# Three-slot rings for the edge-key and neighbour-row gathers, with the self term added one step later

A Trainium2 kernel in raw Bass, reviewed for correctness before it was run.

## The reference

~~~python
import numpy as np
import jax
import jax.numpy as jnp
def _softmax(x, axis=-1):
    return jax.nn.softmax(x, axis=axis)
def _gelu(x):
    return jax.nn.gelu(x, approximate=True)
def _silu(x):
    return jax.nn.silu(x)
def _sigmoid(x):
    return jax.nn.sigmoid(x)
def _layernorm(x, axis=-1, eps=1e-05):
    m = jnp.mean(x, axis=axis, keepdims=True)
    v = jnp.var(x, axis=axis, keepdims=True)
    return (x - m) / jnp.sqrt(v + eps)
def _scatter_add(tgt, idx, src, axis=0):
    return tgt.at[idx].add(src)
def _segment_sum(src, seg, n):
    return jax.ops.segment_sum(src, seg, n)
kernel_name = 'mk_gnn_ffn_d1_gnn_r8_99539a'
def setup_inputs(seed: int=0):
    np.random.seed(seed)
    _w = jnp.asarray
    def _rec_inputs():
        import jax
        import jax.numpy as jnp
        _gk = jax.random.key(seed)
        x = -0.0002117 + 1 * jax.random.normal(jax.random.fold_in(_gk, 1), (12500, 256), jnp.float32)
        src = jax.random.randint(jax.random.fold_in(_gk, 2), (200000,), 0, 12500, jnp.int32)
        dst = jax.random.randint(jax.random.fold_in(_gk, 3), (200000,), 0, 12500, jnp.int32)
        _o = jnp.argsort(dst, stable=True)
        src = src[_o]
        dst = dst[_o]
        return (x, src, dst)
    x, src, dst = _rec_inputs()
    def _L0_gnn_setup():
        import jax, jax.numpy as jnp
        import numpy as np
        N_NODES = 12500
        N_EDGES = 400000
        IN_FEATS = 256
        OUT_FEATS = 256
        key = jax.random.key(seed)
        k1, k2, k3, k4 = jax.random.split(key, 4)
        x = jax.random.normal(k1, (N_NODES, IN_FEATS), dtype=jnp.float32)
        edge_index = jax.random.randint(k2, (2, N_EDGES), 0, N_NODES, dtype=jnp.int64)
        bound = 1.0 / np.sqrt(2 * IN_FEATS)
        W = jax.random.uniform(k3, (OUT_FEATS, 2 * IN_FEATS), minval=-bound, maxval=bound, dtype=jnp.float32)
        b = jax.random.uniform(k4, (OUT_FEATS,), minval=-bound, maxval=bound, dtype=jnp.float32)
        return {'x': x, 'edge_index': edge_index, 'W': W, 'b': b}
    _L0_gnn_all = _L0_gnn_setup()
    _L0_gnn_in = {k: v for k, v in _L0_gnn_all.items() if k in ('W', 'b')}
    del _L0_gnn_all
    def _L0_ffn_setup():
        import jax, jax.numpy as jnp
        import numpy as np
        NUM_EXPERTS = 8
        TOP_K = 2
        B, S, D = (8, 1024, 256)
        def _moe(tokens, router_w, w1, b1, w2, b2):
            N = tokens.shape[0]
            E = router_w.shape[0]
            logits = tokens.astype(jnp.float32) @ router_w.astype(jnp.float32).T
            probs = jax.nn.softmax(logits, axis=-1)
            rw, re = jax.lax.top_k(probs, TOP_K)
            if TOP_K > 1:
                rw = rw / jnp.maximum(rw.sum(-1, keepdims=True), 1e-12)
            rw = rw.astype(tokens.dtype)
            combine = jnp.zeros((N, E), tokens.dtype).at[jnp.arange(N)[:, None], re].set(rw)
            out = tokens
            for e in range(E):
                h = jax.nn.gelu(tokens @ w1[e] + b1[e], approximate=False)
                y = h @ w2[e] + b2[e]
                out = out + combine[:, e:e + 1] * y
            return out
        key = jax.random.key(seed)
        ks = jax.random.split(key, 4)
        scale = 1.0 / np.sqrt(D).astype(np.float32)
        return {'input_embeddings': jax.random.normal(ks[0], (B, S, D), jnp.float32), 'router_w': jax.random.normal(ks[1], (NUM_EXPERTS, D), jnp.float32) * scale, 'w1': jax.random.normal(ks[2], (NUM_EXPERTS, D, D), jnp.float32) * scale, 'b1': jnp.zeros((NUM_EXPERTS, D), jnp.float32), 'w2': jax.random.normal(ks[3], (NUM_EXPERTS, D, D), jnp.float32) * scale, 'b2': jnp.zeros((NUM_EXPERTS, D), jnp.float32)}
    _L0_ffn_all = _L0_ffn_setup()
    _L0_ffn_in = {k: v for k, v in _L0_ffn_all.items() if k in ('router_w', 'w1', 'b1', 'w2', 'b2')}
    del _L0_ffn_all
    return {'x': x, 'src': src, 'dst': dst, 'L0_gnn_W': _L0_gnn_in['W'], 'L0_gnn_b': _L0_gnn_in['b'], 'L0_ffn_router_w': _L0_ffn_in['router_w'], 'L0_ffn_w1': _L0_ffn_in['w1'], 'L0_ffn_b1': _L0_ffn_in['b1'], 'L0_ffn_w2': _L0_ffn_in['w2'], 'L0_ffn_b2': _L0_ffn_in['b2']}
def reference(x, src, dst, L0_gnn_W, L0_gnn_b, L0_ffn_router_w, L0_ffn_w1, L0_ffn_b1, L0_ffn_w2, L0_ffn_b2):
    import jax
    import jax.numpy as jnp
    def _L0_gnn_ref(x, edge_index, W, b):
        import jax, jax.numpy as jnp
        import numpy as np
        N_NODES = 12500
        N_EDGES = 400000
        IN_FEATS = 256
        OUT_FEATS = 256
        dst, src = (edge_index[0], edge_index[1])
        agg = jnp.zeros_like(x).at[dst].set(x[src])
        h = jnp.concatenate((x, agg), axis=-1)
        return h @ W.T + b
    def _L0_ffn_ref(input_embeddings, router_w, w1, b1, w2, b2):
        import jax, jax.numpy as jnp
        import numpy as np
        NUM_EXPERTS = 8
        TOP_K = 2
        B, S, D = (8, 1024, 256)
        def _moe(tokens, router_w, w1, b1, w2, b2):
            N = tokens.shape[0]
            E = router_w.shape[0]
            logits = tokens.astype(jnp.float32) @ router_w.astype(jnp.float32).T
            probs = jax.nn.softmax(logits, axis=-1)
            rw, re = jax.lax.top_k(probs, TOP_K)
            if TOP_K > 1:
                rw = rw / jnp.maximum(rw.sum(-1, keepdims=True), 1e-12)
            rw = rw.astype(tokens.dtype)
            combine = jnp.zeros((N, E), tokens.dtype).at[jnp.arange(N)[:, None], re].set(rw)
            out = tokens
            for e in range(E):
                h = jax.nn.gelu(tokens @ w1[e] + b1[e], approximate=False)
                y = h @ w2[e] + b2[e]
                out = out + combine[:, e:e + 1] * y
            return out
        b, s, d = input_embeddings.shape
        tokens = input_embeddings.reshape(b * s, d)
        return _moe(tokens, router_w, w1, b1, w2, b2).reshape(b, s, d)
    edge_index = jnp.stack([src, dst])
    x = x + _L0_gnn_ref(_layernorm(x, axis=-1), edge_index, L0_gnn_W, L0_gnn_b)
    x = x + _L0_ffn_ref(_layernorm(x, axis=-1)[None], L0_ffn_router_w, L0_ffn_w1, L0_ffn_b1, L0_ffn_w2, L0_ffn_b2)[0]
    return x
_drawn_inputs = setup_inputs
def setup_inputs(seed=0):
    import zlib
    import numpy as np
    out = dict(_drawn_inputs(seed))
    spreads = {'L0_ffn_b1': (0.0, 0.349), 'L0_ffn_b2': (0.0, 0.1)}
    factors = {}
    for name, (base, spread) in spreads.items():
        noise = np.random.default_rng([zlib.crc32(name.encode()), seed]).standard_normal(out[name].shape)
        drawn = base * np.exp(spread * noise) if base else spread * noise
        out[name] = jnp.asarray(drawn.astype(out[name].dtype))
    for name, factor in factors.items():
        out[name] = (out[name] * factor).astype(out[name].dtype)
    return out
~~~

## The kernel before

This version passed the check below.

Parts that the change does not touch are left out, as marked.

~~~python
import concourse.bass as bass
from concourse import mybir
from concourse.alu_op_type import AluOpType as ALU
from contextlib import ExitStack
P = 128
N = 12500
D = 256
E = 8
EDGES = 200000
T = (N + P - 1) // P
TAIL = N - (T - 1) * P
NP = T * P
CH = 125
NCH = EDGES // CH
GC = 32
NG = NCH // GC
BITS = 7
EXP0 = 16
POW0 = 4 * 6 + 1
KEPT = 70
ND = NG // 2
LAG = 2
IB = ND - LAG
PA = ND + 1
KP, KR = 100, 4
H1, H2 = 4, 25
TP = H1 * H2
assert TP >= T
KEY = 16384
B = 7
NB = T // B
G = E * (E - 1) // 2
NT = (N + G * (P - 1)) // P
AHEAD = 4
NW = (NT + AHEAD - 1) // AHEAD
EBITS = 3
ROW = D + 4
PADID = NP - 1
DEPTH = 8
BLK = 9
PAIRS = T // 2
LBANK = [2, 3, 6, 7]
TBANK = [0, 1, 4, 5]
PBANK = [4, 5, 0, 1, 6, 7]
RG = 28
ROUTED = [(n, min(RG, T - n)) for n in range(0, T, RG)]
PIECES = [(n, B) for n in range(0, T - B, B)] + [(91, 4), (95, 3)]
TURNED = [(n, t, min(2, first + more - t)) for n, (first, more) in enumerate(PIECES) for t in range(first, first + more, 2)]
OB = 7
SCALE = 64.0
EPS = 1e-5
def gathered(n):
    return 16 * sum(PIECES[k][1] for k in range(n % 2, n + 1, 2))
def turned(t):
    return sum(at < t for _, at, _ in TURNED)
class Count:
    def __init__(self, eng, sem):
        self.eng, self.sem, self.base, self.n = eng, sem, 0, 0
    def start(self, base):
        self.base, self.n = base, 0
    def done(self, instruction):
        instruction.then_inc(self.sem, 1)
        self.n += 1
    def settle(self):
        self.eng.wait_ge(self.sem, self.base + self.n)
def gnn_moe(nc, x, src_cols, edge_rows, wg, bg, rw, w1, b1, w2, b2, out):
    f32, f16, bf16, i32, u16, u8 = (mybir.dt.float32, mybir.dt.float16, mybir.dt.bfloat16, mybir.dt.int32, mybir.dt.uint16,
                               mybir.dt.uint8)
    ACT = mybir.ActivationFunctionType
    AX = mybir.AxisListType
    ds = bass.ds
    SIZE = {f32: 4, i32: 4, f16: 2, bf16: 2, u16: 2}
    agg_rows = nc.dram_tensor("agg_rows", [NP + P, D], f32).ap()
    tok_rows = nc.dram_tensor("tok_rows", [NP, ROW], f32).ap()
    key_rows = nc.dram_tensor("key_rows", [NCH, 2 * CH], i32).ap()
    ctx = ExitStack()
    with ctx:
        def sb(name, shape, dt):
            return ctx.enter_context(nc.sbuf_tensor(name, shape, dt))
        def sem(name):
            return ctx.enter_context(nc.semaphore(name))
# ... lines 82 to 94 left out
        eps = sb("eps", [P, 1], f32)
        cid = sb("cid", [P, T], i32)
        nid = sb("nid", [P, T], f32)
        gat = sb("gat", [P, T], i32)
        latest_chunk = sb("latest_chunk", [P, 2, T], f32)
        field_of = sb("field_of", [P, T], i32)
        meta = sb("meta", [P, T, 4], f32)
        std = sb("std", [P, T], f32)
# ... lines 103 to 116 left out
        identg = sb("identg", [64, G, 2], bf16)
        tab = sb("tab", [1, NW], i32)
        pow2 = sb("pow2", [P, NG], i32)
        kcode = sb("kcode", [P, CH], f32)[:, :]
        tri = sb("tri", [P, P], bf16)[:, :]
        ones = sb("ones", [P, P], bf16)[:, :]
# ... lines 123 to 125 left out
        class Arena:
            def __init__(self, base, size):
                self.at, self.base, self.size = 0, base, size
            def take(self, shape, dt):
# ... lines 130 to 136 left out
                if len(names) > 1:
                    a = a.rearrange(f"p ({' '.join(names)}) -> p {' '.join(names)}",
                                    **{k: s for k, s in zip(names, shape[1:])})
                return a
        xs = Arena(big, T * D * 4).take([P, T, D], f32)
        one = Arena(arena, arena_bytes)
        lo7 = one.take([CH, NCH], bf16)
        hi1 = one.take([CH, NCH], bf16)
        hi2 = one.take([CH, NCH], bf16)
        prep = Arena(arena, arena_bytes)
        prep.at = one.at
        srcs = prep.take([CH, NCH], i32)
        part = prep.take([CH, NCH], i32)
        oh_lo = one.take([CH, GC, P, 2], bf16)
        oh_hi = one.take([CH, GC, TP, 2], bf16)
        oh_1 = one.take([CH, GC, H1, 2], bf16)
        oh_2 = one.take([CH, GC, H2, 2], bf16)
        weigh = one.take([CH, GC, H1, 2], bf16)
        iota = one.take([P, P, 2], bf16)
        xn = one.take([P, 2, 2, D], f32)
        xh = one.take([P, 2, 2 * D], f16)
        xl = one.take([P, 2, 2 * D], f16)
        pb = one.take([P, 2, 2 * D], f32)
        wst = one.take([P, 2, 2 * D], f32)
        wgf = wst.rearrange("p k d -> p (k d)")
        onesh = one.take([P, P], f16)
        brow = one.take([P, D], f16)
        bpart = xn[0:1, 0, :, :].rearrange("p a d -> p (a d)").bitcast(f16)[:, 0:3 * D].rearrange("p (n d) -> p n d", d=D)
        brest = pb[0:1, 0, 0:D]
        late = Arena(big, T * D * 4)
        late.at = KEPT * D * 4
        vbuf = late.take([P, NG, T], f32)
        two = Arena(arena, arena_bytes)
        t32 = Arena(arena, arena_bytes).take([P, 2, B, D], f32)
        er = two.take([P, 2, B, 2 * CH], i32)
        found = two.take([P, B, CH], f32)
        wm = two.take([P, B], f32)
        wmi = two.take([P, B], i32)
        wabs = two.take([P, B], f32)
        pg = two.take([P, 2, B, D], f32)
        tTh = two.take([P, 4, 2 * D], f16)
        tTl = two.take([P, 4, 2 * D], f16)
        rwx = two.take([P, 2, E], f32)
        rwh = two.take([P, 2, 2, E], f16)
        b2t = two.take([P, E, D], f32)
        three = Arena(big, T * D * 4)
        lgc, ohc = (three.take([P, RG, E], f32) for _ in range(2))
        mx, q1, q2, m2 = (three.take([P, T], f32) for _ in range(4))
        av, bv, uu, vv, ww = (three.take([P, RG], f32) for _ in range(5))
        pidp = three.take([P, T], bf16)
        hot = three.take([P, PAIRS, G, 2], bf16)
        e2v, dv, rv, is1, is2, w2v, w1a, w2a, w1b, w2b = (three.take([P, T], f32) for _ in range(10))
        placed = three.take([P, PAIRS, G, 2], f32)
        counts = three.take([G, T], f32)
        upto = three.take([G, T], f32)
        zeros = three.take([G, T], f32)
        before_i = three.take([G, T], i32)
        part_i = three.take([G, 2, T], i32)
        base = three.take([64, T], bf16)
        gcol = three.take([G, 4], f32)
        gcol_i = three.take([G, 2], i32)
        ntb = three.take([G, 2], bf16)
        spread = three.take([64, PAIRS, G, 2], bf16)
        passed_ends = three.take([G, NT], bf16)
        slot = three.take([P, T], f32)
        slot_i = three.take([P, T], i32)
        half_i = three.take([P, 2, T], i32)
        halves = three.take([P, 2, T], bf16)
        onlo = three.take([P, 2, OB, P, 2], bf16)
# ... lines 206 to 220 left out
        bank = [ctx.enter_context(nc.psum_tensor(f"bank{i}", [P, 512], f32)) for i in range(8)]
        s_src, s_small, s_wg = sem("s_src"), sem("s_small"), sem("s_wg")
        wgs_ready, s_edges, keys_ready, s_keys = sem("wgs_ready"), sem("s_edges"), sem("keys_ready"), sem("s_keys")
        s_x = [sem(f"s_x{i}") for i in range(NB // 2)]
        s_wst = [sem("s_wst0"), sem("s_wst1")]
        w_prep = sem("w_prep")
        zeroed, iota_ready, consts_ready = sem("zeroed"), sem("iota_ready"), sem("consts_ready")
        pool_done, vec_done, act_done = sem("pool_done"), sem("vec_done"), sem("act_done")
        self_taken = sem("self_taken")
        std_ready, ln_ready, var_ready = sem("std_ready"), sem("ln_ready"), sem("var_ready")
        onehots_ready, onehots_used = sem("onehots_ready"), sem("onehots_used")
        xn_ready, xt_ready, xh_ready, xl_ready = sem("xn_ready"), sem("xt_ready"), sem("xh_ready"), sem("xl_ready")
        rest_ready, w_high = sem("rest_ready"), sem("w_high")
        g_ready, self_added, agg_copied = sem("g_ready"), sem("self_added"), sem("agg_copied")
        brow_zeroed, bparts_ready, s_brows = sem("brow_zeroed"), sem("bparts_ready"), sem("s_brows")
        agg_stored = [sem("agg_stored0"), sem("agg_stored1")]
        s_brow = sem("s_brow")
        cid_ready, scaled = sem("cid_ready"), sem("scaled")
        er_full = [sem("er_full0"), sem("er_full1")]
        er_used, gat_ready = sem("er_used"), sem("gat_ready")
        consts3_ready = sem("consts3_ready")
        s_b2, b2_scaled = sem("s_b2"), sem("b2_scaled")
        pg_full = [sem("pg_full0"), sem("pg_full1")]
        pg_used = sem("pg_used")
        t_ready, tt_ready, ttc_ready, lg_ready = sem("t_ready"), sem("tt_ready"), sem("ttc_ready"), sem("lg_ready")
        ttl_ready, rw_ready = sem("ttl_ready"), sem("rw_ready")
        rows_stored = [sem("rows_stored0"), sem("rows_stored1")]
        m2_ready, lexp_ready = sem("m2_ready"), sem("lexp_ready")
        meta_ready, meta_stored = sem("meta_ready"), sem("meta_stored")
        hot_ready, counts_ready, nt_ready, start_ready = (sem("hot_ready"), sem("counts_ready"), sem("nt_ready"),
                                                          sem("start_ready"))
        ends_ready, spread_ready, place_ready, tabp_ready, tab_ready = (
            sem("ends_ready"), sem("spread_ready"), sem("place_ready"), sem("tabp_ready"), sem("tab_ready"))
        on_ready, on_used, gidx_ready = sem("on_ready"), sem("on_used"), sem("gidx_ready")
        onhi_ready, onval_ready = sem("onhi_ready"), sem("onval_ready")
        xg_full = [sem(f"xg_full{i}") for i in range(DEPTH)]
        xd_ready, xth_ready, xtl_ready, h_ready, gelu_ready, hh_ready, hl_ready, y_ready = (
            sem(n) for n in ("xd_ready", "xth_ready", "xtl_ready", "h_ready", "gelu_ready", "hh_ready", "hl_ready",
                             "y_ready"))
        bias_ready, biases_ready, res_ready, oa_ready, o_ready = (
            sem(n) for n in ("bias_ready", "biases_ready", "res_ready", "oa_ready", "o_ready"))
        out_stored = [sem(f"out_stored{i}") for i in range(DEPTH)]
        block = ctx.enter_context(nc.Block())
        x_chunk = T // len(s_x)
        keys = [w2s[w][c].rearrange("p e d -> p (e d)").bitcast(i32)[0:KP, 0:KR * 2 * CH]
                for w in range(2) for c in range(2)]
        def key_part(rows, q):
            return rows[q * KP * KR:(q + 1) * KP * KR, :].rearrange("(p r) c -> p (r c)", r=KR)
        def tokens(a, t, n):
            return a[ds(t * P, n * P), :].rearrange("(s p) d -> p s d", p=P)
        def tile(i, u, d):
            return i + (u + d) // DEPTH, (u + d) % DEPTH
        def wait_tile(eng, semaphore, i, u, more):
            count = i * DEPTH + (u + more)
            if not isinstance(count, int) or count > 0:
                eng.wait_ge(semaphore, count)
        def schedule(eng, step):
            known = {}
            if eng is nc.tensor:
                for j in range(-2, NT + 2):
                    load_experts(eng, known, 0, j)
                    step(j // DEPTH, j % DEPTH, j, known)
                return
            for j in range(-2, DEPTH):
                load_experts(eng, known, 0, j)
# ... lines 286 to 306 left out
        def _(sp):
            def load_x(c):
                n = x_chunk if c < len(s_x) - 1 else x_chunk - 1
                sp.dma_start(xs[:, c * x_chunk:c * x_chunk + n, :], tokens(x, c * x_chunk, n)).then_inc(s_x[c], 16)
            sp.dma_start(srcs, src_cols).then_inc(s_src, 16)
            sp.wait_ge(s_src, 16)
# ... lines 313 to 320 left out
            sp.wait_ge(s_small, 48)
            sp.dma_start(agg_rows[NP:NP + P, :], bgs[:, :]).then_inc(s_brow, 16)
            sp.wait_ge(brow_zeroed, 1)
            sp.wait_ge(bparts_ready, 1)
# ... lines 325 to 335 left out
            def store_and_load(i, k, w, e):
                store_agg(i, k)
                sp.wait_ge(w_prep, i - IB)
                load_weight(w, e, k)
            sp.wait_ge(keys_ready, 1)
            for q in range(4):
                sp.dma_start(key_part(key_rows, q), keys[q]).then_inc(s_keys, 16)
            sp.wait_ge(wgs_ready, 1)
            for k in range(2):
# ... lines 345 to 350 left out
            for i in range(IB + 1, IB + 2 * E - 1):
                m = i - IB + 1
                if i == IB + 3:
                    sp.wait_ge(zeroed, 1)
                    for c in range(KEPT // x_chunk, len(s_x)):
                        load_x(c)
                    sp.dma_start(xs[0:TAIL, T - 1, :], x[(T - 1) * P:N, :]).then_inc(s_x[-1], 16)
                store_and_load(i, i % 2, (w1, w2)[m // E], m % E)
            for i in range(IB + 2 * E - 1, T // 2):
# ... lines 360 to 366 left out
            for n, (first, more) in enumerate(PIECES):
                sp.wait_ge(t_ready, first + more)
                sp.dma_start(tok_rows[first * P:(first + more) * P, 0:D].rearrange("(s p) d -> p s d", p=P),
                             t32[:, n % 2, 0:more, :]).then_inc(rows_stored[n % 2], 16)
            sp.wait_ge(meta_ready, 1)
            sp.dma_start(tok_rows[:, D:ROW].rearrange("(t p) m -> p t m", p=P), meta[:, :, :]).then_inc(meta_stored, 16)
# ... lines 373 to 375 left out
        def _(pool):
# ... lines 377 to 385 left out
            gp.memset(eps[:, :], EPS).then_inc(iota_ready, 1)
            gp.iota(nid[:, :], [[P, T]], 0, 1, allow_small_or_imprecise_dtypes=True).then_inc(consts_ready, 1)
            did.done(gp.memset(ident[:, :], 0.0))
            did.done(gp.memset(identh[:, :], 0.0))
# ... lines 390 to 393 left out
            for m, v in ((ident, 1.0), (identh, 1.0), (nidenth, -1.0), (idents, SCALE)):
                gp.affine_select(out=m[:, :], in_=m[:, :], compare_op=ALU.not_equal, fill=v, base=0,
                                 pattern=[[-1, P]], channel_multiplier=1).then_inc(consts_ready, 1)
            gp.iota(kcode, [[KEY, CH]], KEY, 0, allow_small_or_imprecise_dtypes=True).then_inc(consts3_ready, 1)
            did.done(gp.memset(tri, 1.0))
            gp.memset(ones, 1.0).then_inc(consts3_ready, 1)
# ... lines 400 to 411 left out
            gp.affine_select(out=tri, in_=tri, compare_op=ALU.is_gt, fill=0.0, base=0,
                             pattern=[[1, P]], channel_multiplier=-1).then_inc(consts3_ready, 1)
            for first in (0, 32):
                did.done(gp.affine_select(out=identg[:, :, :], in_=identg[:, :, :], compare_op=ALU.not_equal, fill=1.0,
                                          base=-first, pattern=[[-1, G], [0, 2]], channel_multiplier=1))
                did.settle()
            g = -1
            for a in range(E - 1):
                g += E - 1 - a
                change = float(a + 3 - E) if a < E - 2 else 0.0
                for r, v in ((0, 1.0 if a < E - 2 else 0.0), (1, change)):
                    did.done(gp.affine_select(out=steps[:, r:r + 1], in_=steps[:, r:r + 1], compare_op=ALU.not_equal,
                                              fill=v, base=-g, pattern=[[0, 1]], channel_multiplier=1))
                did.settle()
            pool.sem_inc(consts3_ready, 1)
            pool.wait_ge(s_keys, 64)
            pool.wait_ge(cid_ready, 1)
            for b in range(NB):
                if b >= 2:
                    pool.wait_ge(er_used, b - 1)
                for s in range(B):
                    t = b * B + s
                    gp.indirect_dma_start(er[:, b % 2, s, :], None, key_rows,
                                          bass.IndirectOffsetOnAxis(cid[:, t:t + 1], 0)).then_inc(er_full[b % 2], 16)
            pool.wait_ge(agg_stored[0], 16 * (T // 4 + 1))
            pool.wait_ge(agg_stored[1], 16 * (T // 4))
            pool.wait_ge(s_brow, 16)
            for n, (first, more) in enumerate(PIECES):
                pool.wait_ge(gat_ready, (first + more - 1) // B + 1)
                if n >= 2:
                    pool.wait_ge(pg_used, n - 1)
                for s in range(more):
                    t = first + s
                    gp.indirect_dma_start(pg[:, n % 2, s, :], None, agg_rows,
                                          bass.IndirectOffsetOnAxis(gat[:, t:t + 1], 0)).then_inc(pg_full[n % 2], 16)
            def gather_tile(j):
                gp.indirect_dma_start(xg[:, j % DEPTH, :], None, tok_rows,
                                      bass.IndirectOffsetOnAxis(gidx[:, j:j + 1], 0)).then_inc(xg_full[j % DEPTH], 16)
            for k in range(2):
                pool.wait_ge(rows_stored[k], 16 * len(PIECES[k::2]))
            pool.wait_ge(gidx_ready, 1)
            pool.wait_ge(meta_stored, 16)
            for j in range(DEPTH):
                gather_tile(j)
            for j in range(NT):
                pool.wait_ge(o_ready, j + 1)
                gp.indirect_dma_start(out, bass.IndirectOffsetOnAxis(gidx[:, j:j + 1], 0), ob[:, j % DEPTH, :], None,
                                      bounds_check=N - 1, oob_is_err=False).then_inc(out_stored[j % DEPTH], 16)
                if j + DEPTH < NT:
                    gather_tile(j + DEPTH)
        @block.scalar
        def _(act):
            sc = nc.scalar
# ... lines 465 to 477 left out
            def row(t):
                return xs[:, ds(t, 1), :].rearrange("p a d -> p (a d)")
            def sums(p, k):
                for h in range(2):
                    last = sc.activation(junk[h], row(2 * p + h), ACT.Identity, accum_out=sumb[:, k, h:h + 1])
                return last
            def means(k):
                adid.done(sc.activation(negm[:, k, :], sumb[:, k, :], ACT.Copy, scale=-1.0 / D))
            def squares(p, k):
                for h in range(2):
                    last = sc.activation(junk[2 + h], row(2 * p + h), ACT.Square, bias=negm[:, k, h:h + 1],
                                         accum_out=sqb[:, k, h:h + 1])
                return last
            def root(k):
                sc.activation(stdb[:, k, :], sqb[:, k, :], ACT.Sqrt, bias=eps[:, :], scale=1.0 / D).then_inc(std_ready, 1)
# ... lines 493 to 495 left out
            def take_self(i, k):
                sc.activation(xs[:, ds(2 * i, 2), :].rearrange("p a d -> p (a d)"), bank[2 + k][:, :], ACT.Copy,
                              scale=1.0 / SCALE).then_inc(self_taken, 1)
            def normalise(i, k):
# ... lines 500 to 662 left out
        def _(pe):
# ... lines 664 to 675 left out
            def node_linear(i, k, first, early):
                pe.wait_ge(xl_ready, i + 1)
                if not first:
                    if early:
                        pe.wait_ge(self_taken, i - 1)
                    elif i >= IB + 2:
                        pe.wait_ge(self_added, i - IB - 1)
                    else:
                        pe.wait_ge(self_taken, i - 1)
# ... lines 685 to 875 left out
        def _(dve):
# ... lines 877 to 920 left out
            def early_mean(p, k):
                of = ds(2 * p, 2)
                ve.tensor_tensor(nmr[:, of], negm[:, k, :], rstd[:, of], ALU.mult).then_inc(ln_ready, 1)
            def layer_norm(p, k):
                of = ds(2 * p, 2)
# ... lines 926 to 944 left out
            def high_products():
# ... lines 946 to 948 left out
                last.then_inc(onehots_ready, 1)
            def add_self(i, k):
                dve.wait_ge(g_ready, i + 1)
                xp = xs[:, ds(2 * i, 2), :].rearrange("p a d -> p (a d)")
# ... lines 953 to 965 left out
            def edge_step(d, k, base):
# ... lines 967 to 970 left out
                early_reciprocal(d, k)
                if more:
                    dve.wait_ge(onehots_ready, d + 1)
                    first_high(d + 1)
                    second_high(d + 1)
                dve.wait_ge(vec_done, base + 1)
                early_mean(d, k)
                if more:
                    did.settle()
                    weigh_high()
                if known and d == 0:
                    linear_weights()
                if known and d == 1:
                    edge_keys()
                if more:
                    for h in range(2):
                        dve.wait_ge(onehots_used, 2 * d + 1 + h)
                        low_onehots(d + 1, h)
                    did.settle()
                else:
                    dve.wait_ge(scaled, ND - 1)
                    did.done(ve.tensor_reduce(latest, vbuf[:, 0:NG - 2, :].rearrange("p g t -> p t g"), AX.X, ALU.max))
            dve.wait_ge(iota_ready, 2 + GC)
# ... lines 994 to 1002 left out
            per = 3
            for d in range(4):
                edge_step(d, d % 2, did.base + did.n)
            before = did.base + did.n - 4 * per
            with dve.Fori(2, ND // 2) as j:
                for k in range(2):
                    edge_step(2 * j + k, k, before + per * (2 * j + k))
            edge_step(ND - 1, (ND - 1) % 2, before + per * (ND - 1))
            for c in range(KEPT // x_chunk):
                dve.wait_ge(s_x[c], 16)
            def node_step(d):
                for c in range(KEPT // x_chunk, len(s_x)):
                    if 2 * (d + 1) == c * x_chunk:
                        dve.wait_ge(s_x[c], 16 if c < len(s_x) - 1 else 32)
                if d + 1 < T // 2:
                    statistics(d + 1, (d + 1) % 2)
                    did.settle()
                    variance((d + 1) % 2)
                if ND - 1 <= d - LAG < T // 2:
                    low_pair(d - LAG, d % 2)
                if d - LAG - 1 >= IB:
                    add_self(d - LAG - 1, (d - LAG - 1) % 2)
                m = d - ND - 1
                if 0 <= m < 2 * E:
                    low_weight(m, m % 2, (w1s, w2s)[m // E], m % E)
                if d < T // 2:
                    if d < PA:
                        early_reciprocal(d, d % 2)
                        did.settle()
                        early_mean(d, d % 2)
                    else:
                        layer_norm(d, d % 2)
            dve.wait_ge(scaled, ND)
            did.settle()
            for g in (NG - 2, NG - 1):
                step(ve.tensor_tensor(latest, latest, vbuf[:, g, :], ALU.max))
            group_of, field = gat, field_of[:, :]
            bits = latest.bitcast(i32)
            step(ve.tensor_scalar(group_of[:, :], bits, 25, None, ALU.logical_shift_right))
            step(ve.tensor_scalar(group_of[:, :], group_of[:, :], float((POW0 + 7 + 4) // 4), 0.0, ALU.subtract, ALU.max))
            step(ve.tensor_scalar(bits, bits, 0x01FF0000, 128 << 23, ALU.bitwise_and, ALU.bitwise_or))
            step(ve.tensor_scalar(chunk, latest, 8.0, float(EXP0), ALU.mult, ALU.subtract))
            step(ve.tensor_scalar(field, chunk, 293.0, None, ALU.mult))
            step(ve.tensor_scalar(field, field, 11, None, ALU.logical_shift_right))
            step(ve.scalar_tensor_tensor(cid[:, :], group_of[:, :], float(GC), field, ALU.mult, ALU.add))
            dve.sem_inc(cid_ready, 1)
            ve.memset(xs[:, T - 1, :], 0.0).then_inc(zeroed, 1)
            steps_left = list(range(ND, T // 2 + LAG + 1))
            for d in steps_left[:2]:
                node_step(d)
            for b in range(NB):
                of = slice(b * B, (b + 1) * B)
                dve.wait_ge(er_full[b % 2], 16 * B * (b // 2 + 1))
                for s in range(B):
                    t = b * B + s
                    last = ve.scalar_tensor_tensor(found[:, s, :], er[:, b % 2, s, 0:CH], nid[:, t:t + 1],
                                                   er[:, b % 2, s, CH:2 * CH], ALU.is_equal, ALU.mult)
                    if s == B // 2:
                        for d in steps_left[2 * b + 2:2 * b + 3]:
                            node_step(d)
                step(last)
                dve.sem_inc(er_used, 1)
                step(ve.tensor_reduce(wm, found, AX.X, ALU.max))
                ve.tensor_copy(wmi, wm)
                step(ve.tensor_scalar(wabs, wm, 0.0, float(NP), ALU.is_equal, ALU.mult))
                step(ve.tensor_scalar(wmi, wmi, KEY - 1, None, ALU.bitwise_and))
                ve.tensor_tensor(gat[:, of], wmi, wabs, ALU.add).then_inc(gat_ready, 1)
                for d in steps_left[2 * b + 3:2 * b + 4]:
                    node_step(d)
            def route(c):
                first, n = ROUTED[c]
                dve.wait_ge(lg_ready, turned(first + n))
                of, pairs_of = slice(first, first + n), slice(first // 2, (first + n) // 2)
                def wide(a):
                    return a[:, of].unsqueeze(2).broadcast_to([P, n, E])
                rk = rank.unsqueeze(1).broadcast_to([P, n, E])
                logit = bank[LBANK[c]][:, 0:n * E].rearrange("p (t e) -> p t e", e=E)
                lg, oh = lgc[:, 0:n, :], ohc[:, 0:n, :]
                a, b, u, v, w = (x[:, 0:n] for x in (av, bv, uu, vv, ww))
                step(ve.tensor_reduce(mx[:, of], logit, AX.X, ALU.max))
                step(ve.tensor_tensor(lg, logit, wide(mx), ALU.subtract))
                step(ve.scalar_tensor_tensor(oh, lg, 0.0, rk, ALU.is_equal, ALU.mult))
                step(ve.tensor_reduce(q1[:, of], oh, AX.X, ALU.max))
                step(ve.tensor_tensor(oh, rk, wide(q1), ALU.is_equal))
                step(ve.scalar_tensor_tensor(lg, oh, -1e30, lg, ALU.mult, ALU.add))
                step(ve.tensor_reduce(m2[:, of], lg, AX.X, ALU.max))
                step(ve.tensor_tensor(oh, lg, wide(m2), ALU.is_equal))
                step(ve.tensor_tensor(oh, oh, rk, ALU.mult))
                step(ve.tensor_reduce(q2[:, of], oh, AX.X, ALU.max))
                ve.tensor_tensor(a, q1[:, of], q2[:, of], ALU.max)
                did.done(ve.tensor_tensor(b, q1[:, of], q2[:, of], ALU.min))
                did.settle()
                ve.tensor_scalar(u, a, float(E - 1), None, ALU.add)
                ve.tensor_scalar(v, a, -1.0, float(E), ALU.mult, ALU.add)
                did.done(ve.tensor_tensor(w, a, b, ALU.subtract))
                did.settle()
                step(ve.tensor_tensor(u, u, v, ALU.mult))
                step(ve.scalar_tensor_tensor(pidp[:, of], u, 0.5, w, ALU.mult, ALU.add))
                ve.tensor_tensor(hot[:, pairs_of, :, :], iota2[:, 1:G + 1, :].unsqueeze(1).broadcast_to([P, n // 2, G, 2]),
                                 pidp[:, of].rearrange("p (t q) -> p t q", q=2).unsqueeze(2).broadcast_to([P, n // 2, G, 2]),
                                 ALU.is_equal).then_inc(hot_ready, 1)
            def low_turned(upto):
                while low_turned.done < upto:
                    m = low_turned.done
                    n = TURNED[m][2]
                    dve.wait_ge(ttc_ready, m + 1)
                    if m >= 4:
                        dve.wait_ge(lg_ready, m - 3)
                    ve.tensor_tensor(tTl[:, m % 4, 0:n * D], bank[TBANK[m % 4]][:, 0:n * D], tTh[:, m % 4, 0:n * D],
                                     ALU.subtract).then_inc(ttl_ready, 1)
                    low_turned.done += 1
            low_turned.done = 0
            flat = rws[:, :, :].rearrange("p c e -> p (c e)")
            step(ve.tensor_scalar(rwx.rearrange("p c e -> p (c e)"), flat, SCALE, None, ALU.mult))
            step(ve.tensor_copy(rwh[:, 0, :, :].rearrange("p c e -> p (c e)"), rwx.rearrange("p c e -> p (c e)")))
            ve.tensor_tensor(rwh[:, 1, :, :], rwx, rwh[:, 0, :, :], ALU.subtract).then_inc(rw_ready, 1)
            dve.wait_ge(self_added, T // 2 - IB)
            for n, (first, more) in enumerate(PIECES):
                of = slice(first, first + more)
                dve.wait_ge(pg_full[n % 2], gathered(n))
                step(ve.tensor_tensor(xs[:, of, :], xs[:, of, :], pg[:, n % 2, 0:more, :], ALU.add))
                dve.sem_inc(pg_used, 1)
                for s in range(more):
                    last = ve.bn_stats(bst3[:, s, :], xs[:, first + s, :])
                step(last)
                for s in range(more):
                    last = ve.bn_aggr(mv[:, first + s, :], bst3[:, s, :])
                step(last)
                dve.sem_inc(var_ready, 1)
                if n >= 1:
                    low_turned(turned(first) - 1)
                dve.wait_ge(std_ready, T // 2 + n + 1)
                step(ve.reciprocal(rstd[:, of], std[:, of]))
                ve.scalar_tensor_tensor(nmr[:, of], mv[:, of, 0], -1.0, rstd[:, of], ALU.mult, ALU.mult
                                        ).then_inc(ln_ready, 1)
                if n == 5 or n == 9:
                    route(n // 4 - 1)
                if n == len(PIECES) - 3:
                    low_turned(turned(first))
                    route(2)
            low_turned(len(TURNED))
            ve.tensor_scalar(meta[:, :, 0], std[:, :], 1.0, None, ALU.add)
            ve.tensor_copy(meta[:, :, 1], mv[:, :, 0])
            ve.memset(zeros, 0.0)
# ... lines 1147 to 1154 left out
            dve.wait_ge(lexp_ready, 1)
            step(ve.tensor_scalar(dv, e2v, 1.0, SCALE, ALU.add, ALU.mult))
            ve.reciprocal(rv, dv)
            dve.wait_ge(counts_ready, 1)
            step(ve.tensor_copy(counts, bank[2][0:G, 0:T]))
            total, tiles, begin, end = (gcol[:, n:n + 1] for n in range(4))
            ve.tensor_reduce(total, counts, AX.X, ALU.add)
            did.done(ve.tensor_tensor_scan(upto, counts, zeros, 0.0, ALU.add, ALU.add))
            did.settle()
            ve.tensor_scalar(gcol_i[:, 0:1], total, float(P - 1), None, ALU.add)
            did.done(ve.tensor_tensor(before_i, upto, counts, ALU.subtract))
            did.settle()
# ... lines 1167 to 1188 left out
            ve.tensor_tensor(meta[:, :, 2], w1a, w2a, ALU.add)
            ve.tensor_tensor(meta[:, :, 3], w1b, w2b, ALU.add).then_inc(meta_ready, 1)
            for n, first in enumerate(range(0, PAIRS, BLK)):
                of = slice(first, min(first + BLK, PAIRS))
# ... lines 1193 to 1202 left out
            step(ve.tensor_copy(halves, half_i))
            def two(row, k):
                return row[:, 2 * OB * k:2 * OB * (k + 1)].rearrange("p (t q) -> p t q", q=2).unsqueeze(2)
            for k in range(PAIRS // OB):
# ... lines 1207 to 1227 left out
            step(ve.tensor_scalar(pad, idf, 0.0, float(PADID + 1), ALU.is_equal, ALU.mult))
            ve.scalar_tensor_tensor(gidx[:, :], idf, -1.0, pad, ALU.add, ALU.add).then_inc(gidx_ready, 1)
            def low_tokens(i, u):
                wait_tile(dve, xth_ready, i, u, 1)
# ... lines 1232 to 1238 left out
            def second_bias(i, u, e):
                wait_tile(dve, bias_ready, i, u, 1)
                ve.scalar_tensor_tensor(ob[:, u, :], b2t[:, ds(e[1], 1), :].rearrange("p a d -> p (a d)"),
                                        xg[:, u, D + 3:D + 4], ob[:, u, :], ALU.mult, ALU.add).then_inc(biases_ready, 1)
            def residual(i, u):
                wait_tile(dve, biases_ready, i, u, 1)
                ve.scalar_tensor_tensor(ob[:, u, :], xg[:, u, 0:D], xg[:, u, D:D + 1], ob[:, u, :], ALU.mult, ALU.add
                                        ).then_inc(res_ready, 1)
            def first_expert(i, u):
                wait_tile(dve, y_ready, i, u, 1)
                wait_tile(dve, res_ready, i, u, 1)
                ve.scalar_tensor_tensor(ob[:, u, :], bank[4 + u % 2][:, 0:D], xg[:, u, D + 2:D + 3], ob[:, u, :],
                                        ALU.mult, ALU.add).then_inc(oa_ready, 1)
            def second_expert(i, u):
                wait_tile(dve, oa_ready, i, u, 1)
                ve.scalar_tensor_tensor(ob[:, u, :], bank[4 + u % 2][:, D:2 * D], xg[:, u, D + 3:D + 4], ob[:, u, :],
                                        ALU.mult, ALU.add).then_inc(o_ready, 1)
            dve.wait_ge(tab_ready, 1)
            dve.wait_ge(b2_scaled, 1)
# ... lines 1258 to 1272 left out
def kernel(x, src, dst, L0_gnn_W, L0_gnn_b, L0_ffn_router_w, L0_ffn_w1, L0_ffn_b1, L0_ffn_w2, L0_ffn_b2):
# ... lines 1274 to 1293 left out
    args = [nc.dram_tensor(k, v.shape, mb.dt.from_np(v.dtype), kind="ExternalInput").ap() for k, v in arrays.items()]
    out = nc.dram_tensor("out", (N, D), mb.dt.float32, kind="ExternalOutput").ap()
# ... lines 1296 to 1298 left out
~~~

## The change

The two indirect-gather buffers, `er` for edge keys and `pg` for neighbour rows, grow from two slots to `RING = 3`, so the Pool queue can run further ahead of the Vector engine. Slot indices, per-slot semaphores, the reuse waits and `gathered` all follow the ring size. In the node loop `add_self` moves one step later and ahead of `low_pair`, so the Vector engine waits on an older matmul result. `steps_left` gains one step to finish the last pair.

~~~diff
--- before.py
+++ after.py
@@ -31,8 +31,9 @@
 NB = T // B
 G = E * (E - 1) // 2
 NT = (N + G * (P - 1)) // P
 AHEAD = 4
+RING = 3
 NW = (NT + AHEAD - 1) // AHEAD
 EBITS = 3
 ROW = D + 4
 PADID = NP - 1
@@ -49,9 +50,9 @@
 OB = 7
 SCALE = 64.0
 EPS = 1e-5
 def gathered(n):
-    return 16 * sum(PIECES[k][1] for k in range(n % 2, n + 1, 2))
+    return 16 * sum(PIECES[k][1] for k in range(n % RING, n + 1, RING))
 def turned(t):
     return sum(at < t for _, at, _ in TURNED)
 class Count:
     def __init__(self, eng, sem):
@@ -167,14 +168,14 @@
         late.at = KEPT * D * 4
         vbuf = late.take([P, NG, T], f32)
         two = Arena(arena, arena_bytes)
         t32 = Arena(arena, arena_bytes).take([P, 2, B, D], f32)
-        er = two.take([P, 2, B, 2 * CH], i32)
+        er = two.take([P, RING, B, 2 * CH], i32)
         found = two.take([P, B, CH], f32)
         wm = two.take([P, B], f32)
         wmi = two.take([P, B], i32)
         wabs = two.take([P, B], f32)
-        pg = two.take([P, 2, B, D], f32)
+        pg = two.take([P, RING, B, D], f32)
         tTh = two.take([P, 4, 2 * D], f16)
         tTl = two.take([P, 4, 2 * D], f16)
         rwx = two.take([P, 2, E], f32)
         rwh = two.take([P, 2, 2, E], f16)
@@ -235,13 +236,13 @@
         brow_zeroed, bparts_ready, s_brows = sem("brow_zeroed"), sem("bparts_ready"), sem("s_brows")
         agg_stored = [sem("agg_stored0"), sem("agg_stored1")]
         s_brow = sem("s_brow")
         cid_ready, scaled = sem("cid_ready"), sem("scaled")
-        er_full = [sem("er_full0"), sem("er_full1")]
+        er_full = [sem(f"er_full{r}") for r in range(RING)]
         er_used, gat_ready = sem("er_used"), sem("gat_ready")
         consts3_ready = sem("consts3_ready")
         s_b2, b2_scaled = sem("s_b2"), sem("b2_scaled")
-        pg_full = [sem("pg_full0"), sem("pg_full1")]
+        pg_full = [sem(f"pg_full{r}") for r in range(RING)]
         pg_used = sem("pg_used")
         t_ready, tt_ready, ttc_ready, lg_ready = sem("t_ready"), sem("tt_ready"), sem("ttc_ready"), sem("lg_ready")
         ttl_ready, rw_ready = sem("ttl_ready"), sem("rw_ready")
         rows_stored = [sem("rows_stored0"), sem("rows_stored1")]
@@ -426,25 +427,25 @@
             pool.sem_inc(consts3_ready, 1)
             pool.wait_ge(s_keys, 64)
             pool.wait_ge(cid_ready, 1)
             for b in range(NB):
-                if b >= 2:
-                    pool.wait_ge(er_used, b - 1)
+                if b >= RING:
+                    pool.wait_ge(er_used, b - RING + 1)
                 for s in range(B):
                     t = b * B + s
-                    gp.indirect_dma_start(er[:, b % 2, s, :], None, key_rows,
-                                          bass.IndirectOffsetOnAxis(cid[:, t:t + 1], 0)).then_inc(er_full[b % 2], 16)
+                    gp.indirect_dma_start(er[:, b % RING, s, :], None, key_rows,
+                                          bass.IndirectOffsetOnAxis(cid[:, t:t + 1], 0)).then_inc(er_full[b % RING], 16)
             pool.wait_ge(agg_stored[0], 16 * (T // 4 + 1))
             pool.wait_ge(agg_stored[1], 16 * (T // 4))
             pool.wait_ge(s_brow, 16)
             for n, (first, more) in enumerate(PIECES):
                 pool.wait_ge(gat_ready, (first + more - 1) // B + 1)
-                if n >= 2:
-                    pool.wait_ge(pg_used, n - 1)
+                if n >= RING:
+                    pool.wait_ge(pg_used, n - RING + 1)
                 for s in range(more):
                     t = first + s
-                    gp.indirect_dma_start(pg[:, n % 2, s, :], None, agg_rows,
-                                          bass.IndirectOffsetOnAxis(gat[:, t:t + 1], 0)).then_inc(pg_full[n % 2], 16)
+                    gp.indirect_dma_start(pg[:, n % RING, s, :], None, agg_rows,
+                                          bass.IndirectOffsetOnAxis(gat[:, t:t + 1], 0)).then_inc(pg_full[n % RING], 16)
             def gather_tile(j):
                 gp.indirect_dma_start(xg[:, j % DEPTH, :], None, tok_rows,
                                       bass.IndirectOffsetOnAxis(gidx[:, j:j + 1], 0)).then_inc(xg_full[j % DEPTH], 16)
             for k in range(2):
@@ -1017,12 +1018,12 @@
                 if d + 1 < T // 2:
                     statistics(d + 1, (d + 1) % 2)
                     did.settle()
                     variance((d + 1) % 2)
+                if d - LAG - 2 >= IB:
+                    add_self(d - LAG - 2, d % 2)
                 if ND - 1 <= d - LAG < T // 2:
                     low_pair(d - LAG, d % 2)
-                if d - LAG - 1 >= IB:
-                    add_self(d - LAG - 1, (d - LAG - 1) % 2)
                 m = d - ND - 1
                 if 0 <= m < 2 * E:
                     low_weight(m, m % 2, (w1s, w2s)[m // E], m % E)
                 if d < T // 2:
@@ -1046,18 +1047,18 @@
             step(ve.tensor_scalar(field, field, 11, None, ALU.logical_shift_right))
             step(ve.scalar_tensor_tensor(cid[:, :], group_of[:, :], float(GC), field, ALU.mult, ALU.add))
             dve.sem_inc(cid_ready, 1)
             ve.memset(xs[:, T - 1, :], 0.0).then_inc(zeroed, 1)
-            steps_left = list(range(ND, T // 2 + LAG + 1))
+            steps_left = list(range(ND, T // 2 + LAG + 2))
             for d in steps_left[:2]:
                 node_step(d)
             for b in range(NB):
                 of = slice(b * B, (b + 1) * B)
-                dve.wait_ge(er_full[b % 2], 16 * B * (b // 2 + 1))
+                dve.wait_ge(er_full[b % RING], 16 * B * (b // RING + 1))
                 for s in range(B):
                     t = b * B + s
-                    last = ve.scalar_tensor_tensor(found[:, s, :], er[:, b % 2, s, 0:CH], nid[:, t:t + 1],
-                                                   er[:, b % 2, s, CH:2 * CH], ALU.is_equal, ALU.mult)
+                    last = ve.scalar_tensor_tensor(found[:, s, :], er[:, b % RING, s, 0:CH], nid[:, t:t + 1],
+                                                   er[:, b % RING, s, CH:2 * CH], ALU.is_equal, ALU.mult)
                     if s == B // 2:
                         for d in steps_left[2 * b + 2:2 * b + 3]:
                             node_step(d)
                 step(last)
@@ -1118,10 +1119,10 @@
             ve.tensor_tensor(rwh[:, 1, :, :], rwx, rwh[:, 0, :, :], ALU.subtract).then_inc(rw_ready, 1)
             dve.wait_ge(self_added, T // 2 - IB)
             for n, (first, more) in enumerate(PIECES):
                 of = slice(first, first + more)
-                dve.wait_ge(pg_full[n % 2], gathered(n))
-                step(ve.tensor_tensor(xs[:, of, :], xs[:, of, :], pg[:, n % 2, 0:more, :], ALU.add))
+                dve.wait_ge(pg_full[n % RING], gathered(n))
+                step(ve.tensor_tensor(xs[:, of, :], xs[:, of, :], pg[:, n % RING, 0:more, :], ALU.add))
                 dve.sem_inc(pg_used, 1)
                 for s in range(more):
                     last = ve.bn_stats(bst3[:, s, :], xs[:, first + s, :])
                 step(last)
~~~

## The check

The check is the build for the chip, then a run in the instruction-level simulator with its race detector on. The run must end, and the outputs must be finite and agree with the reference within bounds. The ways it can end:

A. it passes
B. a data race: two accesses to the same memory (SBUF, PSUM or DRAM) that nothing orders, a PSUM bank conflict among them
C. a semaphore race: a wait that different increments can meet, or an increment or clear that is not ordered with a wait and can change what the wait sees
D. deadlock or hang: instructions wait on each other for ever, whether the build finds the cycle, the simulator stops, or the run times out
E. NaN or inf turns up in an output or on the way
F. wrong values: finite, but they differ from the reference by more than the check allows
G. a read of memory that was never written or still holds another tile's data, or an access out of bounds
H. the build refuses the kernel: no space, an operand or instruction that the hardware rules do not allow, or a check of the builder such as low-precision accumulation
I. the chip stops the program with an error

## The review, before the run

**Ring counts.** These close.
- Pool refills `er` slot b%3 after `er_used >= b-2`, so batch b-3 has been read. DVE waits `16 * B * (b // RING + 1)`, which is 112 per use of a slot.
- For `pg`, piece n waits `pg_used >= n-2`, and `gathered(n)` sums the same residue class.
- Each slot has its own semaphore, and a slot's next increments are issued only after its reader has finished. No wait can be met by the wrong gather.

**Node loop.** This closes too.
- `add_self(d - LAG - 2, d % 2)` has i = d-4, so d%2 equals i%2.
- `node_linear(i)` needs `self_added >= i-IB-1`, which means `add_self(i-2)`. That now runs at d = i+2, just before `low_pair(i)`, which the PE needs anyway. No cycle appears.
- The last pair, 48, falls at d = 52. `range(ND, T // 2 + LAG + 2)` is 25..52, or 28 steps. The b loop uses indices up to 27 at b = 12, so `self_added` reaches 26 = T//2 - IB.

**Arena layout.** `one` and `two` both start at byte 0 of the same arena, so a larger `er` and `pg` move everything after them.

Bytes per partition in `one`:
- `oh_lo` 9600–25984, `oh_hi` to 38784, `oh_1` to 39296, `oh_2` to 42496
- `weigh` to 43008, `iota` to 43520, `xn` to 47616, `xh` to 49664, `xl` to 51712
- `pb` 51712–55808, with slot 1 from 53760
- `wst` to 59904, `onesh` to 60160, `brow` to 60672

Bytes in `two`, before and after:
- `er` ends at 14000, now 21000; `found` and the three small vectors end at 17584, now 24584
- `pg` ends at 31920, now 46088; `tTh` at 36016, now 50184; `tTl` at 40112, now 54280
- `rwx` and `rwh` were 40112–40240, now 54280–54408
- `b2t` was 40240–48432, now 54408–62600

**Overlaps that are ordered.**
- `er` and `found` lie over `lo7`, `hi1`, `hi2` and `oh_lo`, all dead before `cid_ready`.
- `pg` slot 2 reaches into `iota` and `xn`, but Pool first waits for every `agg_stored`, and each store follows the PE reads of `xn`.
- `tTh` and `tTl` cover `xh`, `xl` and part of `pb`. They are written after a `pg_full` wait, which carries the same ordering.

**Overlap that is not ordered.** `rwx` and `rwh` now lie inside `pb[:, 1, :]`. By its shape and slot count, `pb` is the staging buffer of the pair products that `store_agg` sends to `agg_rows`.

DVE writes `step(ve.tensor_scalar(rwx...` right after the b loop. That is before `dve.wait_ge(self_added, ...)` and before any `pg_full` wait. By then DVE has waited on `er_full` and on `g_ready` up to 49. Neither says that the store of pair 47, the last user of slot 1, has finished reading.

Only Pool is shown waiting `agg_stored[1]` up to 16*24, and DVE inherits that at its first `pg_full` wait, which comes later. If ACT fills `pb`, its copy of pair 47 is not ordered with the write either. At the old offset, `rwx` lay in dead `oh_2`, which made the early write safe. Alignment padding of 32 or 64 bytes would not move it out of slot 1.

**Also moved.** `b2t` now covers the end of `pb` slot 1, `wst`, `onesh` and `brow`. Its load is in omitted lines. If it is issued just after the last store, the Trainium skill's "DMA: Bandwidth & Descriptors" says that placing both on the same queue is not a substitute for a wait on the store's completion semaphore.

**Space.** `two` now needs 62600 bytes, while `one` needs 60672. `arena_bytes` is not shown. An arena sized exactly to `one` would fail at build.

**Numerics.** Arithmetic, dtypes and PSUM use are unchanged.

**Least trusted place.** The early `rwx`/`rwh` write over `pb` slot 1.

A 12%, B 63%, C 1%, D 3%, E 1%, F 4%, G 2%, H 13%, I 1%

Forecast: B.

## The result

The version failed with a data race.

~~~text
RaceCondition: Single-core race (core 0)
WRITE(arena) without proper synchronization with prior op READ(arena) that updates agg_stored1 to 384, but this WRITE only waited on agg_stored1 >= 352. The prior op is SDMA packets on HWDGE queue of SP (qSPDynamicHW) engines 0,1,2,3,4,5,6,7,8,9,10,11,12,13,14,15 (#88 on engine 0).
Prior Instruction I-198 :  SP DMACopy wait:S[agg_copied]>=48 out=[dt.float32@agg_rows_set+3080192:[[256, 128], [32768, 2], [1, 256]]] in=[dt.float32@arena_set+13440:[[17664, 128], [256, 2], [1, 256]]] queue=qSPDynamicHW mode=Copy oob_is_err=True cce_op=AluOpType.bypass single_packet=False ant_dge_precooked=True  update:S[agg_stored1]+=16
Current Instruction I-22398 : DVE TensorScalarPtr out=[dt.float32@arena_set+13584:[[17664, 128], [1, 16]]] in=[dt.float32@rws_set:[[16, 128], [1, 16]], 64] op0=AluOpType.mult reverse0=False op1=AluOpType.bypass reverse1=False apply_transpose=False is_tensor_scalar_addr=False is_scalar_tensor_tensor=False is_tensor_tensor_scan=False negate_second_output=False  update:S[vec_done]++1
~~~

## The repair

A later version passed the same check. Against the failing version:

~~~diff
--- before.py
+++ after.py
@@ -171,21 +171,24 @@
         t32 = Arena(arena, arena_bytes).take([P, 2, B, D], f32)
         er = two.take([P, RING, B, 2 * CH], i32)
         found = two.take([P, B, CH], f32)
         wm = two.take([P, B], f32)
         wmi = two.take([P, B], i32)
         wabs = two.take([P, B], f32)
         pg = two.take([P, RING, B, D], f32)
         tTh = two.take([P, 4, 2 * D], f16)
         tTl = two.take([P, 4, 2 * D], f16)
-        rwx = two.take([P, 2, E], f32)
-        rwh = two.take([P, 2, 2, E], f16)
         b2t = two.take([P, E, D], f32)
+        edge = Arena(arena, arena_bytes)
+        edge.at = arena_bytes - 128
+        rwx = edge.take([P, 2, E], f32)
+        rwh = edge.take([P, 2, 2, E], f16)
+        assert max(one.at, two.at) <= arena_bytes - 128
         three = Arena(big, T * D * 4)
         lgc, ohc = (three.take([P, RG, E], f32) for _ in range(2))
         mx, q1, q2, m2 = (three.take([P, T], f32) for _ in range(4))
         av, bv, uu, vv, ww = (three.take([P, RG], f32) for _ in range(5))
         pidp = three.take([P, T], bf16)
         hot = three.take([P, PAIRS, G, 2], bf16)
         e2v, dv, rv, is1, is2, w2v, w1a, w2a, w1b, w2b = (three.take([P, T], f32) for _ in range(10))
         placed = three.take([P, PAIRS, G, 2], f32)
         counts = three.take([G, T], f32)
~~~

## Why

**The fault.** `one` and `two` are two layouts of the same `arena`, both starting at byte 0. The change enlarges `er` and `pg` to `RING` slots, which pushes every later buffer of `two` to a higher offset. `rwx` and `rwh` slide from dead memory into a staging slot whose last store is not ordered before their write.

**Offsets, in bytes per partition.** The takes are counted with each start rounded up to 32. That rounding is inferred, but it reproduces the address in the message exactly.

| buffer | two slots | three slots |
|---|---|---|
| `er` ends | 14000 | 21000 |
| `pg` ends | 31968 | 46144 |
| `tTl` ends | 40160 | 54336 |
| `rwx` | 40160–40224 | 54336–54400 |
| `rwh` | 40224–40288 | 54400–54464 |

In `one`, `oh_2` occupies 39296–42496 and `pb` occupies 51712–55808, with `pb[:, 1]` from 53760. The old place of `rwx` was inside `oh_2`. The new place is inside `pb[:, 1]`.

**The message.** The prior read starts at fp32 element 13440, which is byte 53760, the start of `pb` slot 1. It covers 512 elements. The write starts at element 13584, which is byte 54336, and covers 16 elements. It is `step(ve.tensor_scalar(rwx.rearrange(...), flat, SCALE, None, ALU.mult))`, with input `rws` and constant 64.

The store writes `agg_rows` at element 3080192. Divided by 256 this is row 12032, so it stores tiles 94 and 95, which are pair 47. Pair 47 is the 24th odd pair, and 16 × 24 = 384.

**Why nothing orders them.** The DVE writes `rwx` after the `er` loop, before `dve.wait_ge(self_added, T // 2 - IB)` and before any `pg_full` wait. Pool does wait, by `pool.wait_ge(agg_stored[1], 16 * (T // 4))`, which is 384. The DVE inherits that order only at its first `pg_full` wait, which comes later in its code. At the write it was known to be behind `agg_stored1 >= 352`, which is 22 odd stores, through pair 43. The lines that carry the 352 are not shown.

**The repair.** It takes `rwx` and `rwh` out of `two` and puts them in a new `edge` arena at `arena_bytes - 128`. The message gives a row of 17664 fp32 elements, so `arena_bytes` is 70656 if it is the whole row. The two buffers need 64 bytes each and fill 70528–70656. `one` ends at 60672, far below. The early write no longer touches `pb`, so this is a cure and not a silencing. No wait was added or needed.

The line `assert max(one.at, two.at) <= arena_bytes - 128` does not cure this run. It stops a later growth of `one` or `two`, as taken above that line, from reaching the corner. `RING`, the ring waits, `add_self` and `steps_left` stay as they were, so the run that passes clears them.

`tTl` and `b2t` still overlap `pb` after the repair, and that version passes. `tTl` is written after the `pg_full` wait. What orders the `b2t` load is in omitted lines.

**Not settled.** The message names only the store's read. Whether the copy that fills slot 1 for pair 47 was also unordered with the write is not shown. A DVE wait for `agg_stored[1] >= 384` before the `rwx` write would order it against the reported read (not run).

## On a chip

It could do harm on a chip. If the write landed before the store had read the slot, tile 94 of `agg_rows` would receive scaled router weights in place of the staged values in columns 144 to 159. This rests on the code and on the skill page "Trainium Architecture — The Big Picture", which calls unsynchronised access to the same memory a real hazard; how often the timing would expose it is not shown.

## The review in hindsight

The review named the fault and the letter. The deciding step was to lay `one` and `two` side by side in bytes, then ask what the DVE had waited on when it wrote `rwx`. It saw that Pool's `agg_stored[1]` wait reaches the DVE only through a later `pg_full` wait, and it named pair 47.

Its offset of 54280 leaves out the padding. The message shows 54336, still inside slot 1, as the review allowed.

Two side suspicions did not hold. On `b2t`, the repaired version still places it over `pb` slot 1 and passes, so omitted lines order its load. On space, the row stride in the message gives 70656 bytes, enough for 62656. Both depended on lines left out, and the review marked them as such.

## What to carry to other kernels

When a buffer grows in an arena that two phases share, recompute the end of that buffer and the offset of every buffer taken after it, and list which buffers of the other phase they now cover. For each new overlap, find the wait on the writing engine itself that comes before its first write. A wait on another engine counts only from the point where the writer waits, directly or through a chain of waits, on work that comes after it. A small buffer written early is safer in a corner that no layout of the arena uses, with an assert to keep it so.
